# A change to a kernel

A Trainium2 kernel in raw Bass. Each change is traced through the code before it is run; then its result is given, and at the end why.

## The inputs

From the reference program:

~~~python
kernel_name = 'mk_gnn_preln_d4_gnn_r8_9f9e7b'
~~~

The reference program's inputs, by name, type and shape:

~~~text
x: float32 [512, 512]
src: int32 [16384]
dst: int32 [16384]
L0_gnn_Wq: float32 [512, 512]
L0_gnn_bq: float32 [512]
L0_gnn_Wk: float32 [512, 512]
L0_gnn_bk: float32 [512]
L0_gnn_Wv: float32 [512, 512]
L0_gnn_bv: float32 [512]
L0_gnn_Wo: float32 [512, 512]
L0_gnn_bo: float32 [512]
L0_gnn_W1: float32 [512, 1024]
L0_gnn_b1: float32 [1024]
L0_gnn_W2: float32 [1024, 512]
L0_gnn_b2: float32 [512]
L0_gnn_g1: float32 [512]
L0_gnn_be1: float32 [512]
L0_gnn_g2: float32 [512]
L0_gnn_be2: float32 [512]
L1_gnn_wc: float32 [512, 512]
L1_gnn_wn: float32 [512, 512]
L1_gnn_bias: float32 [512]
L2_gnn_gate_W: float32 [512, 4]
L2_gnn_gate_b: float32 [4]
L2_gnn_Wl: float32 [4, 2, 512, 512]
L2_gnn_bl: float32 [4, 2, 512]
L2_gnn_Wr: float32 [4, 2, 512, 512]
L3_gnn_W: float32 [512, 512]
L3_gnn_b: float32 [512]
~~~

## The kernel

This version passes the check below. Parts that the changes do not touch are left out, as marked.

~~~python
from contextlib import ExitStack
import numpy as np
import concourse.bass as bass
from concourse import mybir
from concourse.alu_op_type import AluOpType as ALU
ACT = mybir.ActivationFunctionType
F32 = mybir.dt.float32
F32R = mybir.dt.float32r
F16 = mybir.dt.float16
BF16 = mybir.dt.bfloat16
I32 = mybir.dt.int32
AX_X = mybir.AxisListType.X
P = 128
EPS = 1e-5
TOP_K = 2
def build(nc, d, out):
    N, D = d["x"].shape
    E = d["src"].shape[0]
    NT = N // P
    DT = D // P
    FT = 2 * D // P
    CH = E // P
    HEADS = 8
    HD = D // HEADS
    PAIRS = HEADS // 2
    EXPERTS = d["L2_gnn_gate_W"].shape[1]
    SCALE = float(HD) ** -0.5
    HN = N // 2
    STEPS = 2 * NT
    HALF = N // 2
    DIGIT = 6
    POOL_HEADS = 2
    UN = 8
    UW = 4
    ACT_CHUNKS = 4
    RING = 32
    SEGMENTS = CH // RING
    FAR = 2.0 ** 100
    W_SCALE = 2.0 ** 9
    assert N == D == 512 and NT == DT == 4 and HD == 64 and CH % RING == 0 and RING % UN == 0
    at = [-(-nc.sbuf_base // 32) * 32]
    def region(size):
        start = at[0]
        at[0] += size
        return start
    def place(name, shape, dt, offset):
        return nc.alloc_sbuf_tensor_at(name, shape, dt, offset=offset)
    MAT = NT * D * 4
# ... lines 49 to 54 left out
    h_sb = place("h_sb", [P, NT, D], F32, rH)
    T_hi = place("T_hi", [P, DT, N], F32R, rT)
    T_lo = place("T_lo", [P, DT, N], F32R, rT + MAT)
    ct_hi = place("ct_hi", [P, NT, N], F32R, rCT)
    ct_lo = place("ct_lo", [P, NT, N], F32R, rCT + MAT)
# ... lines 60 to 69 left out
    VZ = 3 * HD
# ... lines 71 to 74 left out
    c_hi = place("c_hi", [P, NT, N], F32R, rVZ)
# ... lines 76 to 107 left out
    def little(name, shape, dt=F32):
        start = small[0]
        size = int(np.prod(shape[1:])) * (2 if dt == BF16 else 4)
        small[0] += -(-size // 32) * 32
        return place(name, shape, dt, start)
# ... lines 113 to 142 left out
    ident = place("ident", [P, P], F32, region(P * 4))
# ... lines 144 to 148 left out
    def matrix(a, rows=slice(0, D), cols=slice(0, D)):
        return a[rows, cols].rearrange("(t p) n -> p t n", p=P)
# ... lines 151 to 155 left out
    FIRST_EXPERT = len(units)
# ... lines 157 to 160 left out
    (WQ, WK, WV, WO, W1A, W1B, W2A, W2B, WN, WC) = range(FIRST_EXPERT)
    W_LAST = len(units) - 1
# ... lines 163 to 166 left out
    LN0, LN1, LN2, LN3, LN4, LN5 = range(6)
# ... lines 168 to 170 left out
    def ln_no(k, t):
        return ln_order.index((k, t)) + 1
    out_order = [(k, t) for k in (LN0, LN3, LN4, LN5) for t in range(NT)]
    def ln_out_no(k, t):
        return out_order.index((k, t)) + 1
    T0, T1, T3, T4, T5 = range(5)
    def tr_no(k, t):
        return NT * k + t + 1
    ctx = ExitStack()
    with ctx:
        ps = ctx.enter_context(nc.psum_tensor("ps", [P, 8, 512], F32))
        def sem(name):
            return ctx.enter_context(nc.semaphore(name))
# ... lines 184 to 214 left out
        h_ready = sem("h_ready")
# ... lines 216 to 221 left out
        v_done, v_sum, v_hi_made, v_lo_made = sem("v_done"), sem("v_sum"), sem("v_hi_made"), sem("v_lo_made")
# ... lines 223 to 226 left out
        exp_done, prob_done, p_hi_made, p_lo_made = sem("exp_done"), sem("prob_done"), sem("p_hi_made"), sem("p_lo_made")
# ... lines 228 to 230 left out
        wo_done = sem("wo_done")
        c_tr, c_hi_made, c_lo_tr, c_lo_made = sem("c_tr"), sem("c_hi_made"), sem("c_lo_tr"), sem("c_lo_made")
# ... lines 233 to 235 left out
        beta_done, beta_hi_made, beta_lo_made = sem("beta_done"), sem("beta_hi_made"), sem("beta_lo_made")
        alpha_done, alpha_added = sem("alpha_done"), sem("alpha_added")
# ... lines 238 to 250 left out
        H_done, H_made, H_hi_made, H_lo_made = sem("H_done"), sem("H_made"), sem("H_hi_made"), sem("H_lo_made")
# ... lines 252 to 258 left out
        def k_bank(j):
            return (4, 5, 6, 0)[j]
        def f32(t):
            return t.bitcast(F32)
        SLOT_BANK = (4, 6, 2)
        def slot_bank(i, g):
            return SLOT_BANK[(2 * i + g) % 3]
        def score_of(i, h):
            half = h // 2 % 2
            return ps[:, slot_bank(i, h // 4) + h % 2, half * HN:(half + 1) * HN]
        def group_scores(i, g):
            bank = slot_bank(i, g)
            return ps[:, bank:bank + 2, :].rearrange("p b (w n) -> p w b n", w=2)
        def scores_by_column(bank, banks):
            return ps[:, bank:bank + banks, :].rearrange("p b (w n) -> p n b w", w=2)
        def attended():
            return ps[:, 0:2, :].rearrange("p b (w n) -> p (b w) n", w=2)
        def probabilities(engine, i, heads):
            e = e_two[i % 2][:, heads]
            return engine.tensor_tensor(e, e, rsum[:, i % 2:i % 2 + 1, :].to_broadcast(list(e.shape)), ALU.mult)
        @block.sync
        def _(sp):
            for t in range(NT):
                sp.dma_start(x_sb[:, t, :], d["x"][t * P:(t + 1) * P, :]).then_inc(x_in[t], 16)
            sp.dma_start(edge_i[:, 0, :], d["src"].rearrange("(p c) -> p c", p=P)).then_inc(edges_in, 16)
            sp.dma_start(edge_i[:, 1, :], d["dst"].rearrange("(p c) -> p c", p=P)).then_inc(edges_in, 16)
            row_free = {B2: (v_sum, NT), GAMMA2: (bo_added, NT), BETA2: (h_ready, NT), BIAS1: (h_ready, NT),
                        B3: (b2_added, NT)}
            def load_row(i):
                name, slot = rows_in[i]
                if i in row_free:
                    sp.wait_ge(*row_free[i])
                sp.dma_start(row[slot][:], d[name].unsqueeze(0).to_broadcast([P, D])).then_inc(row_in[slot], 16)
            def load_bl(e):
                if e >= 2:
                    sp.wait_ge(own_made, NT * (e - 1))
                sp.dma_start(row_bl[e % 2][:], d["L2_gnn_bl"][e, 1].unsqueeze(0).to_broadcast([P, D]))\
                  .then_inc(bl_in[e % 2], 16)
            def load_columns():
                with nc.allow_non_contiguous_dma("small per-partition vectors"):
                    for dst, src in ((bq, d["L0_gnn_bq"].rearrange("(j p) -> p j", p=P)),
                                     (bk, d["L0_gnn_bk"].rearrange("(j p) -> p j", p=P)),
                                     (b1[:], d["L0_gnn_b1"].rearrange("(j p) -> p j", p=P)),
                                     (gate_w[:], d["L2_gnn_gate_W"].rearrange("(t p) e -> p t e", p=P)),
                                     (gate_b[:], d["L2_gnn_gate_b"].unsqueeze(0).to_broadcast([P, EXPERTS]))):
                        sp.dma_start(dst, src).then_inc(cols_in, 16)
                    for e in range(EXPERTS):
                        sp.dma_start(bl0[:, e, :], d["L2_gnn_bl"][e, 0].rearrange("(j p) -> p j", p=P))\
                           .then_inc(cols_in, 16)
# ... lines 308 to 339 left out
            def split_lo(u):
                gp.wait_ge(hi_made, u + 1)
                if u >= 2:
                    gp.wait_ge(*w_spent[u - 2])
                s = u % 2
                first = gp.tensor_tensor(w_lo[s][:, 0:2], stage[s][:, 0:2], f32(w_hi[s][:, 0:2]), ALU.subtract)
                if u == WQ:
                    first.then_inc(lo_made, 1)
                    return
                gp.tensor_tensor(w_lo[s][:, 2:4], stage[s][:, 2:4], f32(w_hi[s][:, 2:4]), ALU.subtract)\
                  .then_inc(lo_made, 1)
            def rstd_of(k):
                for t in range(NT):
                    power(ln_no(k, t))
            def power(n):
                gp.wait_ge(ln_var, n)
                gp.tensor_tensor(rstd[:, n - 1:n], vareps[:, n - 1:n], half_neg, ALU.pow).then_inc(ln_rstd, 1)
            def add_row(i, t, target, done):
                slot = rows_in[i][1]
                if t == 0:
                    gp.wait_ge(row_in[slot], 16 * (1 + sum(s == slot for _, s in rows_in[:i])))
                ins = gp.tensor_tensor(target[:, t, :], target[:, t, :], row[slot][:], ALU.add)
                ins.then_inc(done, 1)
            def split_p_lo(i):
                for g in range(2):
                    gp.wait_ge(p_hi_made, 2 * i + g + 1)
                    if i >= 1:
                        gp.wait_ge(pv_done, 2 * i + g - 1)
                    heads = slice(g * HEADS // 2, (g + 1) * HEADS // 2)
                    gp.tensor_tensor(p_lo[:, heads], e_two[i % 2][:, heads], f32(p_hi[:, heads]),
                                     ALU.subtract).then_inc(p_lo_made, 1)
# ... lines 371 to 412 left out
        def _(act):
            def split_hi(u):
                act.wait_ge(stage_in[u % 2], 16 * (u // 2 + 1))
                if u >= 2:
                    act.wait_ge(*w_spent[u - 2])
                nc.scalar.activation(w_hi[u % 2][:], stage[u % 2][:], ACT.Copy).then_inc(hi_made, 1)
            def normalise(k, t, dst, src, func):
                n = ln_no(k, t)
                act.wait_ge(ln_scale, ln_out_no(k, t))
                nc.scalar.activation(dst[:, t, :], src[:, t, :], func, scale=rstd[:, n - 1:n],
                                     bias=shift[:, n - 1:n]).then_inc(ln_out, 1)
            def transposed_hi(k, bank, only=None):
                for t in range(NT) if only is None else [only]:
                    act.wait_ge(tr_done, tr_no(k, t))
                    nc.scalar.activation(T_hi[:, :, t * P:(t + 1) * P],
                                         ps[:, bank + t, :].rearrange("p (k n) -> p k n", k=DT),
                                         ACT.Copy).then_inc(tr_hi, 1)
            for t in range(NT):
                normalise(LN0, t, h_sb, x_sb, ACT.Relu)
            split_hi(WQ)
            def packed_one_hots(first, count):
                with act.Fori(0, count // UN) as g:
                    turn = g + first // UN
                    if first >= RING:
                        act.wait_ge(onehot_used, g + (first - RING) // UN + 1)
                    act.wait_ge(onehot_act, turn + 1)
                    for s in range(ACT_CHUNKS):
                        c = g * UN + (first + UN - ACT_CHUNKS + s)
                        last = nc.scalar.activation(distance[:, s, :], iota_n[:, 0:HALF], ACT.Abs,
                                                    bias=edge_neg[:, bass.ds(c, 1)])
                    last.then_inc(distance_made, 1)
                    act.wait_ge(distance_made, turn + 1)
                    slot = g * UN + (first % RING + UN - ACT_CHUNKS)
                    nc.scalar.activation(one_dst[:, bass.ds(slot, ACT_CHUNKS), :], distance[:], ACT.Relu, scale=-1.0,
                                         bias=one_col).then_inc(onehot_act, 1)
# ... lines 448 to 473 left out
            def exponentials(i):
                if i == 1:
                    act.wait_ge(v_lo_made, NT)
                for g in range(2):
                    if i >= 2:
                        act.wait_ge(p_lo_made, 2 * i + g - 3)
                    act.wait_ge(centred, 2 * i + g + 1)
                    heads = e_two[i % 2][:, g * HEADS // 2:(g + 1) * HEADS // 2]
                    nc.scalar.activation(heads.rearrange("p (w b) n -> p w b n", w=2), group_scores(i, g), ACT.Exp,
                                         scale=SCALE).then_inc(exp_done, 1)
            def attended_hi(half):
                act.wait_ge(pv_done, 2 * NT * (half + 1))
                nc.scalar.activation(T_hi[:, :, half * HN:(half + 1) * HN], attended(), ACT.Copy)\
                  .then_inc(att_hi_made, 1)
            exponentials(0)
            for i in range(STEPS):
                if i + 1 < STEPS:
                    exponentials(i + 1)
                for g in range(2):
# ... lines 493 to 496 left out
                        act.wait_ge(pv_done, 2 * i + g - 1)
                    heads = slice(g * HEADS // 2, (g + 1) * HEADS // 2)
                    nc.scalar.activation(p_hi[:, heads], e_two[i % 2][:, heads], ACT.Copy).then_inc(p_hi_made, 1)
                if i == NT:
                    attended_hi(0)
            attended_hi(1)
            for t in range(NT):
                act.wait_ge(c_tr, t + 1)
                nc.scalar.activation(c_hi[:, t, :], ps[:, t, :], ACT.Copy).then_inc(c_hi_made, 1)
            split_hi(W1B)
            transposed_hi(T1, 4)
            for j in range(FT):
                if j == DT:
                    split_hi(W2A)
                act.wait_ge(ff_done, j + 1)
                nc.scalar.activation(ff_hi[:, j, :], ps[:, j, :], ACT.Relu, bias=b1[:, j:j + 1])\
                  .then_inc(ff_hi_made, 1)
            split_hi(W2B)
            split_hi(WN)
            for t in range(NT):
                normalise(LN3, t, h_sb, x_sb, ACT.Relu)
                if t >= 1:
                    transposed_hi(T3, 4, t - 1)
            split_hi(WC)
            transposed_hi(T3, 4, NT - 1)
            for t in range(NT):
                act.wait_ge(beta_done, t + 1)
                nc.scalar.activation(R_hi[:, t, :], ps[:, t, :], ACT.Copy).then_inc(beta_hi_made, 1)
            split_hi(FIRST_EXPERT)
            split_hi(FIRST_EXPERT + 1)
            act.wait_ge(gamma_done, NT)
            for t in range(NT):
                normalise(LN4, t, h_sb, x_sb, ACT.Relu)
                act.wait_ge(ln_out, ln_out_no(LN4, t))
                nc.scalar.activation(R_hi[:, t, :], h_sb[:, t, :], ACT.Copy).then_inc(hr_hi_made, 1)
                if t >= 1:
                    transposed_hi(T4, 0, t - 1)
            transposed_hi(T4, 0, NT - 1)
            for j in range(DT):
                act.wait_ge(agg_sum, j + 1)
                nc.scalar.activation(agg_hi[:, j, :], tmp[:, j, :], ACT.Copy).then_inc(agg_hi_made, 1)
            act.wait_ge(gexp_ask, 1)
            nc.scalar.activation(gate[:], logit[:], ACT.Exp).then_inc(gexp_done, 1)
# ... lines 540 to 570 left out
        def _(v):
            order = [0]
            def link(ins):
                order[0] += 1
                ins.then_inc(dve, 1)
                v.wait_ge(dve, order[0])
            def norm_stats(k, t, src):
                n = ln_no(k, t)
                link(nc.vector.bn_stats(stats[:], src[:, t, :]))
                link(nc.vector.bn_aggr(moments[:, n - 1, :], stats[:]))
                nc.vector.tensor_scalar(vareps[:, n - 1:n], moments[:, n - 1, 1:2], EPS, None, ALU.add)\
                  .then_inc(ln_var, 1)
            def norm_shift(k, t):
                n = ln_no(k, t)
                v.wait_ge(ln_rstd, n)
                nc.vector.scalar_tensor_tensor(shift[:, n - 1:n], moments[:, n - 1, 0:1], -1.0, rstd[:, n - 1:n],
                                               ALU.mult, ALU.mult).then_inc(ln_scale, 1)
            def norm_scaled(k, t, gain, goal, base):
                n = ln_no(k, t)
                link(nc.vector.scalar_tensor_tensor(h_sb[:, t, :], h_sb[:, t, :], moments[:, n - 1, 0:1], gain[:],
                                                    ALU.subtract, ALU.mult))
                v.wait_ge(ln_rstd, n)
                return nc.vector.scalar_tensor_tensor(goal, h_sb[:, t, :], rstd[:, n - 1:n], base, ALU.mult, ALU.add)
            def wait_row(i):
                slot = rows_in[i][1]
                v.wait_ge(row_in[slot], 16 * (1 + sum(s == slot for _, s in rows_in[:i])))
                return row[slot]
            def transposed_lo(k, bank, t):
                v.wait_ge(tr_hi, tr_no(k, t))
                cols = slice(t * P, (t + 1) * P)
                nc.vector.tensor_tensor(T_lo[:, :, cols], ps[:, bank + t, :].rearrange("p (k n) -> p k n", k=DT),
                                        f32(T_hi[:, :, cols]), ALU.subtract).then_inc(tr_lo, 1)
            for t in range(NT):
                v.wait_ge(x_in[t], 16)
                norm_stats(LN0, t, x_sb)
                if t >= 1:
                    norm_shift(LN0, t - 1)
# ... lines 608 to 615 left out
            link(nc.vector.tensor_tensor(edge_w[:], upper[:, 0, :], upper[:, 1, :], ALU.mult))
            nc.vector.tensor_scalar(edge_neg[:], edge_m[:, 1, :], -1.0, None, ALU.mult).then_inc(onehot_act, 1)
            v.wait_ge(consts, 4)
            nc.vector.tensor_scalar(neg_ident[:], ident[:], -1.0, None, ALU.mult).then_inc(neg_made, 1)
            def packed_one_hots(first, count):
                with v.Fori(0, count // UN) as g:
                    if first >= RING:
                        v.wait_ge(onehot_used, g + (first - RING) // UN + 1)
                    for s in range(UN):
                        c = g * UN + (first + s)
                        slot = g * UN + (first % RING + s)
                        if s < UN - ACT_CHUNKS:
                            nc.vector.tensor_scalar(one_dst[:, bass.ds(slot, 1), :].squeeze(1), iota_n[:, 0:HALF],
                                                    edge_m[:, 1, bass.ds(c, 1)], None, ALU.is_equal)
                        last = nc.vector.tensor_scalar(one_src[:, bass.ds(slot, 1), :].squeeze(1), iota_n[:, 0:HALF],
                                                       edge_m[:, 0, bass.ds(c, 1)], edge_w[:, bass.ds(c, 1)],
                                                       ALU.is_equal, ALU.mult)
                    last.then_inc(onehot, 1)
            packed_one_hots(0, UN)
            v.wait_ge(hi_made, 1)
            nc.vector.tensor_tensor(w_lo[0][:, 2:4], stage[0][:, 2:4], f32(w_hi[0][:, 2:4]), ALU.subtract)\
              .then_inc(wq_rest_made, 1)
            for t in range(NT):
                transposed_lo(T0, 0, t)
            packed_one_hots(UN, RING // 2 - UN)
            packed_one_hots(RING // 2, RING // 2)
            v.wait_ge(cols_in, 16 * (5 + EXPERTS))
            for j in range(PAIRS):
                v.wait_ge(q_hi_made, j + 1)
                nc.vector.scalar_tensor_tensor(q_lo[:, j, :], ps[:, j, :], bq[:, j:j + 1], f32(q_hi[:, j, :]),
                                               ALU.add, ALU.subtract).then_inc(q_lo_made, 1)
            packed_one_hots(RING, RING)
# ... lines 648 to 652 left out
            packed_one_hots(3 * RING, RING)
            v.wait_ge(onehot_used, CH // UN)
            link(nc.vector.tensor_scalar(packed[:], ps[:, 7, :].rearrange("p (m n) -> p m n", m=2), W_SCALE, 2.0 ** 24,
                                         ALU.mult, ALU.min))
# ... lines 657 to 679 left out
                def whole_one_hots(s, c):
                    nc.vector.tensor_scalar(all_dst[:, s, :], iota_n[:], edge_f[:, 1, bass.ds(c, 1)], None,
                                            ALU.is_equal)
                    nc.vector.tensor_scalar(all_src[:, s, :], iota_n[:], edge_f[:, 0, bass.ds(c, 1)], None,
                                            ALU.is_equal).then_inc(all_onehot, 1)
# ... lines 685 to 717 left out
            def attended_lo(half):
                cols = slice(half * HN, (half + 1) * HN)
                v.wait_ge(att_hi_made, half + 1)
                nc.vector.tensor_tensor(T_lo[:, :, cols], attended(), f32(T_hi[:, :, cols]),
                                        ALU.subtract).then_inc(att_lo_made, 1)
# ... lines 723 to 728 left out
            for i in range(STEPS):
# ... lines 730 to 732 left out
                if i == NT + 1:
                    attended_lo(0)
                v.wait_ge(exp_done, 2 * (i + 1))
                r = rsum[:, i % 2, :]
                if i >= 2:
# ... lines 738 to 742 left out
                probabilities(nc.vector, i, slice(0, HEADS // 2)).then_inc(prob_done, 1)
                probabilities(nc.vector, i, slice(HEADS // 2, HEADS - POOL_HEADS)).then_inc(prob_done, 1)
            g1_row, be1_row = wait_row(GAMMA1), wait_row(BETA1)
            def h1_start(t):
                v.wait_ge(wo_done, t + 1)
                v.wait_ge(bo_added, t + 1)
                link(nc.vector.tensor_tensor(h_sb[:, t, :], ps[:, 4 + t, :], h_sb[:, t, :], ALU.add))
                norm_stats(LN1, t, h_sb)
            def h1_finish(t):
                norm_scaled(LN1, t, g1_row, h_sb[:, t, :], be1_row[:]).then_inc(h_ready, 1)
            h1_start(0)
            h1_start(1)
            attended_lo(1)
            h1_finish(0)
            h1_start(2)
            h1_finish(1)
            h1_start(3)
            h1_finish(2)
            transposed_lo(T1, 4, 0)
            h1_finish(3)
            for t in range(1, NT):
                transposed_lo(T1, 4, t)
            v.wait_ge(c_hi_made, NT)
            link(nc.vector.tensor_reduce(out_deg[:], f32(c_hi[:]), AX_X, ALU.add))
            for j in range(DT):
                v.wait_ge(ff_hi_made, j + 1)
                link(nc.vector.tensor_scalar(tmp[:, j, :], ps[:, j, :], b1[:, j:j + 1], 0.0, ALU.add, ALU.max))
                nc.vector.tensor_tensor(ff_lo[:, j, :], tmp[:, j, :], f32(ff_hi[:, j, :]),
# ... lines 771 to 777 left out
            with v.If(slow > 0):
                v.wait_ge(c_lo_tr, NT)
                nc.vector.tensor_copy(c_lo[:], ps[:, 4:8, :]).then_inc(c_lo_made, 1)
                v.wait_ge(c_lo_made, 1)
# ... lines 782 to 796 left out
            g2_row = wait_row(GAMMA2)
            def x1_finish(t):
                v.wait_ge(be2_added, t + 1)
                link(norm_scaled(LN2, t, g2_row, x_sb[:, t, :], x_sb[:, t, :]))
                norm_stats(LN3, t, x_sb)
            for t in range(NT):
                v.wait_ge(w2_done, t + 1)
                v.wait_ge(b2_added, t + 1)
                ins = nc.vector.tensor_tensor(h_sb[:, t, :], ps[:, t, :], h_sb[:, t, :], ALU.add)
                ins.then_inc(y2_read, 1)
                v.wait_ge(y2_read, t + 1)
                norm_stats(LN2, t, h_sb)
                if t >= 2:
                    norm_shift(LN3, t - 2)
                if t >= 1:
                    x1_finish(t - 1)
            norm_shift(LN3, NT - 2)
            transposed_lo(T3, 4, 0)
            x1_finish(NT - 1)
            norm_shift(LN3, NT - 1)
            for t in range(1, NT):
                transposed_lo(T3, 4, t)
            for t in range(NT):
                v.wait_ge(beta_hi_made, t + 1)
                nc.vector.tensor_tensor(R_lo[:, t, :], ps[:, t, :], f32(R_hi[:, t, :]), ALU.subtract)\
                  .then_inc(beta_lo_made, 1)
            v.wait_ge(cols_in, 16 * (5 + EXPERTS))
            link(nc.vector.tensor_copy(gw_hi[:], gate_w[:]))
            nc.vector.tensor_tensor(gw_lo[:], gate_w[:], f32(gw_hi[:]), ALU.subtract).then_inc(gate_split, 1)
            for t in range(NT):
                v.wait_ge(alpha_done, t + 1)
                v.wait_ge(bias1_added, t + 1)
                nc.vector.tensor_tensor(x_sb[:, t, :], ps[:, 4 + t, :], x_sb[:, t, :], ALU.add)\
                  .then_inc(alpha_added, 1)
            v.wait_ge(alpha_added, NT)
            def row_lo(t):
                v.wait_ge(hr_hi_made, t + 1)
                nc.vector.tensor_tensor(R_lo[:, t, :], h_sb[:, t, :], f32(R_hi[:, t, :]), ALU.subtract)\
                  .then_inc(hr_lo_made, 1)
# ... lines 836 to 855 left out
            def over_experts(a):
                return a[:].unsqueeze(2).to_broadcast([P, NT, EXPERTS])
# ... lines 858 to 900 left out
                def add_expert(t):
                    v.wait_ge(expert_out, NT * e + t + 1)
                    ins = nc.vector.tensor_tensor(x_sb[:, t, :], x_sb[:, t, :], part[:, t, :], ALU.add)
                    ins.then_inc(x3_made, 1)
                    if e == EXPERTS - 1:
                        v.wait_ge(x3_made, NT * e + t + 1)
                        norm_stats(LN5, t, x_sb)
# ... lines 908 to 931 left out
            def finish(t):
                v.wait_ge(last_relu, t + 1)
                nc.vector.scalar_tensor_tensor(x_sb[:, t, :], tmp[:, t, :], no_edge_nan[:, t:t + 1], x_sb[:, t, :],
                                               ALU.add, ALU.add).then_inc(x4_made, 1)
# ... lines 936 to 942 left out
        def _(pe):
            def mm3(goal, a_hi, a_lo, b_hi, b_lo, start, stop, **kw):
                nc.tensor.matmul(goal, a_hi, b_hi, start=start, stop=False, **kw)
                nc.tensor.matmul(goal, a_hi, b_lo, start=False, stop=False, **kw)
                return nc.tensor.matmul(goal, a_lo, b_hi, start=False, stop=stop, **kw)
            def weights(u):
                pe.wait_ge(lo_made, u + 1)
                return w_hi[u % 2], w_lo[u % 2]
            def col(t):
                return slice(t * P, (t + 1) * P)
            def transposes(bank, t):
                for j in range(DT):
                    last = nc.tensor.transpose(ps[:, bank + t, col(j)], h_sb[:, t, col(j)], ident[:])
                last.then_inc(tr_done, 1)
            def rows_tile(bank, t, w, done):
                for k in range(DT):
                    last = mm3(ps[:, bank + t, :], T_hi[:, k, col(t)], T_lo[:, k, col(t)], w[0][:, k, :],
                               w[1][:, k, :], k == 0, k == DT - 1)
                last.then_inc(done, 1)
            def sums_over_edges(bank, counts_hi, counts_lo, r_hi, r_lo, ready, value, together, done):
                def products(k, t):
                    goal = ps[:, bank + t, :]
                    nc.tensor.matmul(goal, counts_hi[:, k, col(t)], r_hi[:, k, :], start=k == 0, stop=False)
                    return nc.tensor.matmul(goal, counts_hi[:, k, col(t)], r_lo[:, k, :], start=False,
                                            stop=k == NT - 1)
                for k in range(together):
                    pe.wait_ge(ready, value + k + 1)
                    for t in range(NT):
                        products(k, t)
                    if k == 0:
                        with pe.If(slow > 0):
                            pe.wait_ge(ready, value + NT)
                            for t in range(NT):
                                for kk in range(NT):
                                    nc.tensor.matmul(ps[:, bank + t, :], counts_lo[:, kk, col(t)], r_hi[:, kk, :],
                                                     start=False, stop=False, skip_group_check=True)
                pe.wait_ge(ready, value + NT)
                for t in range(NT):
                    for k in range(together, NT):
                        last = products(k, t)
                    last.then_inc(done, 1)
            def count_segment(n):
                with pe.Fori(0, RING // UN) as g:
                    pe.wait_ge(onehot, g + (n * (RING // UN) + 1))
                    pe.wait_ge(onehot_act, g + (n * (RING // UN) + 2))
                    for s in range(UN):
                        rows = one_src[:, bass.ds(g * UN + s, 1), :].squeeze(1)
                        for m in range(2):
                            cols = one_dst[:, bass.ds(g * UN + s, 1), m * P:(m + 1) * P].squeeze(1)
                            last = nc.tensor.matmul(ps[:, 7, m * HALF:(m + 1) * HALF], cols, rows,
                                                    start=False, stop=False, skip_group_check=True)
                    last.then_inc(onehot_used, 1)
            for t in range(NT):
                pe.wait_ge(ln_out, ln_out_no(LN0, t))
                pe.wait_ge(consts, 4)
                transposes(0, t)
            pe.wait_ge(zero_made, 1)
            nc.tensor.matmul(ps[:, 7, :], zeros[:, 0:P], zeros[:], start=True, stop=False, skip_group_check=True)
            pe.wait_ge(tr_lo, tr_no(T0, NT - 1))
            hi, lo = weights(WQ)
            pe.wait_ge(wq_rest_made, 1)
            for j in range(DT):
# ... lines 1005 to 1017 left out
            count_segment(1)
            count_segment(2)
            pe.wait_ge(q_lo_made, PAIRS)
            pe.wait_ge(k_lo_made, PAIRS)
            w = weights(WV)
            for t in range(NT // 2):
                rows_tile(0, t, w, v_done)
            count_segment(3)
            for t in range(NT // 2, NT):
                rows_tile(0, t, w, v_done)
            pe.wait_ge(total_ask, 1)
            nc.tensor.matmul(ps[0:1, 7, 0:1], checked[:, 0:1], one_col, start=True, stop=True).then_inc(total_done, 1)
            pe.wait_ge(flag_made, 1)
            slow = pe.value_load(slow_flag[0:1, 0:1], min_val=0, max_val=1)
            with pe.If(slow > 0):
                def count(slot, value, start):
                    pe.wait_ge(all_onehot, value)
                    for t in range(NT):
                        last = nc.tensor.matmul(ps[:, 4 + t, :], all_dst[:, slot, col(t)], all_src[:, slot, :],
                                                start=start, stop=False, skip_group_check=True)
                    last.then_inc(all_used, 1)
# ... lines 1039 to 1044 left out
            def twice(a):
                return a.unsqueeze(1).to_broadcast([P, 2, HN])
            def scores(i, g):
                mt, half, n = i % NT, i // NT, 2 * i + g
                if n == 0:
                    pe.wait_ge(neg_made, 1)
                    pe.wait_ge(ct_ready, 1)
                elif n == 2:
                    pe.wait_ge(v_sum, NT)
                elif n > 2:
                    pe.wait_ge(exp_done, n - 2)
                q = slice(half * HN, (half + 1) * HN)
                for b in range(2):
                    nc.tensor.matmul(ps[:, slot_bank(i, g) + b, :], neg_ident[:], twice(no_edge[:, mt, q]),
                                     start=True, stop=False, skip_group_check=True)
                for h in range(4 * g, 4 * g + 4):
                    rows, j = slice(HD * (h % 2), HD * (h % 2 + 1)), h // 2
                    last = mm3(score_of(i, h), k_hi[rows, j, col(mt)], k_lo[rows, j, col(mt)], q_hi[rows, j, q],
                               q_lo[rows, j, q], False, False, skip_group_check=True)
                if g:
                    last.then_inc(score_done, 1)
            def centre(i, g):
                pe.wait_ge(max_done, i + 1)
                for b in range(2):
                    last = nc.tensor.matmul(ps[:, slot_bank(i, g) + b, :], neg_ident[:], twice(m_bf[:]), start=False,
                                            stop=True, skip_group_check=True)
                last.then_inc(centred, 1)
            def values(i, part_no):
                mt = i % NT
                if i == 0:
                    pe.wait_ge(v_lo_made, NT)
                    pe.wait_ge(vz_zero, 2)
                if i == NT:
                    pe.wait_ge(att_lo_made, 1)
                pe.wait_ge(p_lo_made, 2 * i + part_no + 1)
                for h in range(4 * part_no, 4 * part_no + 4):
                    cols = slice(HD * (h % 2), HD * (h % 2) + P)
                    goal = ps[:, h // 4, (h // 2 % 2) * HN:(h // 2 % 2 + 1) * HN]
                    last = mm3(goal, vz_hi[:, mt, h // 2, cols], vz_lo[:, mt, h // 2, cols], p_hi[:, h, :],
                               p_lo[:, h, :], mt == 0 and h % 4 == 0, mt == NT - 1 and h % 4 == 3,
                               skip_group_check=True)
                last.then_inc(pv_done, 1)
            scores(0, 0)
            scores(0, 1)
            scores(1, 0)
            for i in range(STEPS):
                centre(i, 0)
                centre(i, 1)
                if i >= 2:
                    values(i - 2, 0)
                if i + 1 < STEPS:
                    scores(i + 1, 1)
                if i >= 2:
                    values(i - 2, 1)
                if i + 2 < STEPS:
                    scores(i + 2, 0)
            values(STEPS - 2, 0)
            values(STEPS - 2, 1)
            pe.wait_ge(exp_done, 2 * STEPS)
            w = weights(WO)
            for t in range(NT // 2):
                rows_tile(4, t, w, wo_done)
            values(STEPS - 1, 0)
            values(STEPS - 1, 1)
            pe.wait_ge(att_lo_made, 2)
            for t in range(NT // 2, NT):
                rows_tile(4, t, w, wo_done)
            def count_transposes(src, bank, done):
                for s in range(NT):
                    for t in range(NT):
                        last = nc.tensor.transpose(ps[:, bank + s, col(t)], f32(src[:, t, col(s)]), ident[:])
                    last.then_inc(done, 1)
            count_transposes(ct_hi, 0, c_tr)
            for t in range(NT):
                pe.wait_ge(h_ready, t + 1)
                transposes(4, t)
            for j in range(DT):
                pe.wait_ge(c_hi_made, j + 1)
            hi, lo = weights(W1A)
            for half in range(2):
                pe.wait_ge(tr_lo, tr_no(T1, 2 * half + 1))
                n = slice(half * HN, (half + 1) * HN)
                for j in range(DT):
                    for k in range(DT):
                        last = mm3(ps[:, j, n], hi[:, k, col(j)], lo[:, k, col(j)], T_hi[:, k, n], T_lo[:, k, n],
                                   half == 0 and k == 0, k == DT - 1, skip_group_check=True)
                    if half:
# ... lines 1132 to 1138 left out
            for half in range(2):
                hi, lo = weights(W2A + half)
                pe.wait_ge(ff_lo_made, DT * (half + 1))
                for t in range(NT):
                    for k in range(DT):
                        f = half * DT + k
                        last = mm3(ps[:, t, :], ff_hi[:, f, col(t)], ff_lo[:, f, col(t)], hi[:, k, :],
                                   lo[:, k, :], f == 0, f == FT - 1)
                    last.then_inc(w2_done if half else w2_half_done, 1)
                if half == 0:
                    with pe.If(slow > 0):
                        pe.wait_ge(ff_lo_made, FT)
                        count_transposes(ct_lo, 4, c_lo_tr)
                        pe.wait_ge(c_lo_made, 1)
                    pe.wait_ge(diag_made, NT)
                    pe.wait_ge(ones_made, 1)
                    for t in range(NT):
                        last = nc.tensor.matmul(ps[:, 4, col(t)], ones[:], tmp[:, t, 0:P], start=True, stop=True)
                    last.then_inc(deg_done, 1)
            pe.wait_ge(deg_made, 1)
            w = weights(WN)
            for t in range(NT):
                pe.wait_ge(ln_out, ln_out_no(LN3, t))
                transposes(4, t)
                if t >= 1:
                    pe.wait_ge(tr_lo, tr_no(T3, t - 1))
                    pe.wait_ge(y2_read, t)
                    rows_tile(0, t - 1, w, beta_done)
            pe.wait_ge(tr_lo, tr_no(T3, NT - 1))
            pe.wait_ge(y2_read, NT)
            rows_tile(0, NT - 1, w, beta_done)
            w = weights(WC)
            for t in range(NT):
                rows_tile(4, t, w, alpha_done)
            pe.wait_ge(beta_lo_made, NT)
            sums_over_edges(0, ct_hi, ct_lo, R_hi, R_lo, beta_lo_made, 0, 1, gamma_done)
            pe.wait_ge(alpha_added, NT)
            for k in range(NT):
                pe.wait_ge(ln_out, ln_out_no(LN4, k))
                transposes(0, k)
                pe.wait_ge(hr_lo_made, k + 1)
                for j in range(DT):
                    goal = ps[:, 4 + j, :]
                    nc.tensor.matmul(goal, R_hi[:, k, col(j)], c_hi[:, k, :], start=k == 0, stop=False)
                    last = nc.tensor.matmul(goal, R_lo[:, k, col(j)], c_hi[:, k, :], start=False, stop=k == NT - 1)
                    if k == NT - 1:
# ... lines 1185 to 1232 left out
                pe.wait_ge(z_lo_made, NT * (e + 1))
                sums_over_edges(4, c_hi, c_lo, z_hi, z_lo, z_lo_made, NT * e, 1, near_done)
            pe.wait_ge(own_made, NT * EXPERTS)
            w = weights(W_LAST)
            for t in range(NT):
                pe.wait_ge(ln_out, ln_out_no(LN5, t))
                transposes(0, t)
                if t >= 1:
                    pe.wait_ge(tr_lo, tr_no(T5, t - 1))
                    pe.wait_ge(expert_sum, NT * (EXPERTS - 1) + t)
                    rows_tile(4, t - 1, w, H_done)
            pe.wait_ge(tr_lo, tr_no(T5, NT - 1))
            rows_tile(4, NT - 1, w, H_done)
            sums_over_edges(0, c_hi, c_lo, R_hi, R_lo, H_lo_made, 0, 2, last_done)
_INS = ["x", "src", "dst",
        *(f"L0_gnn_{n}" for n in ("Wq", "bq", "Wk", "bk", "Wv", "bv", "Wo", "bo", "W1", "b1", "W2", "b2", "g1",
                                  "be1", "g2", "be2")),
        "L1_gnn_wc", "L1_gnn_wn", "L1_gnn_bias",
        *(f"L2_gnn_{n}" for n in ("gate_W", "gate_b", "Wl", "bl", "Wr")), "L3_gnn_W", "L3_gnn_b"]
def kernel(**inputs):
# ... lines 1253 to 1256 left out
    for name in _INS:
        a = np.ascontiguousarray(inputs[name])
        arrays[f"in_{name}"] = a
        d[name] = nc.dram_tensor(f"in_{name}", a.shape, mybir.dt.from_np(a.dtype), kind="ExternalInput").ap()
    out = nc.dram_tensor("out", arrays["in_x"].shape, F32, kind="ExternalOutput").ap()
# ... lines 1262 to 1265 left out
~~~

## The check

Each version is built for the chip and then run in the instruction-level simulator with its race detector on. The run must end, and the outputs must be finite and agree with the reference within bounds. A version can fail by a data race, a semaphore race, a deadlock, NaN or inf, wrong values, a read of memory that it has not written, or a refusal by the build. The simulator fills memory that was never written with NaN and refuses most reads of bytes that still belong to an earlier tile. The race detector takes semaphore waits and drains, with what follows from them, as order. Queue order serves between TensorE's matmuls and transposes, except in the row-tile case below; on another engine it does not order a compute instruction's write after an earlier compute instruction's read, whatever the distance. It also counts as data races, when nothing orders them, two engines on one PSUM bank and 32-partition quadrant, reads included; two matmuls from different row tiles of one tiling mode into one bank and quadrant; and two Pool instructions in which different Q7 cores both read or both write the same 16 partitions, the cores being counted from each operand's start partition. A wait on an engine's compute instruction covers its earlier compute instructions. Most reads of SBUF or PSUM bytes last written under another tensor's name are refused, padding included.

## Change 1, to the kernel above

~~~diff
--- before.py
+++ after.py
@@ -174,6 +174,7 @@
     def ln_out_no(k, t):
         return out_order.index((k, t)) + 1
     T0, T1, T3, T4, T5 = range(5)
+    C_ROWS = (2, 3, 0, 1)
     def tr_no(k, t):
         return NT * k + t + 1
     ctx = ExitStack()
@@ -271,6 +272,8 @@
             return ps[:, bank:bank + 2, :].rearrange("p b (w n) -> p w b n", w=2)
         def scores_by_column(bank, banks):
             return ps[:, bank:bank + banks, :].rearrange("p b (w n) -> p n b w", w=2)
+        def wo_bank(t):
+            return (6, 7, 4, 5)[t]
         def attended():
             return ps[:, 0:2, :].rearrange("p b (w n) -> p (b w) n", w=2)
         def probabilities(engine, i, heads):
@@ -424,8 +427,9 @@
             def transposed_hi(k, bank, only=None):
                 for t in range(NT) if only is None else [only]:
                     act.wait_ge(tr_done, tr_no(k, t))
+                    place_of = wo_bank(t) if k == T1 else bank + t
                     nc.scalar.activation(T_hi[:, :, t * P:(t + 1) * P],
-                                         ps[:, bank + t, :].rearrange("p (k n) -> p k n", k=DT),
+                                         ps[:, place_of, :].rearrange("p (k n) -> p k n", k=DT),
                                          ACT.Copy).then_inc(tr_hi, 1)
             for t in range(NT):
                 normalise(LN0, t, h_sb, x_sb, ACT.Relu)
@@ -500,11 +504,14 @@
                 if i == NT:
                     attended_hi(0)
             attended_hi(1)
-            for t in range(NT):
-                act.wait_ge(c_tr, t + 1)
-                nc.scalar.activation(c_hi[:, t, :], ps[:, t, :], ACT.Copy).then_inc(c_hi_made, 1)
+            for t in range(NT // 2):
+                transposed_hi(T1, None, t)
+            for n, s in enumerate(C_ROWS):
+                act.wait_ge(c_tr, n + 1)
+                nc.scalar.activation(c_hi[:, s, :], ps[:, s, :], ACT.Copy).then_inc(c_hi_made, 1)
+            for t in range(NT // 2, NT):
+                transposed_hi(T1, None, t)
             split_hi(W1B)
-            transposed_hi(T1, 4)
             for j in range(FT):
                 if j == DT:
                     split_hi(W2A)
@@ -598,7 +605,8 @@
             def transposed_lo(k, bank, t):
                 v.wait_ge(tr_hi, tr_no(k, t))
                 cols = slice(t * P, (t + 1) * P)
-                nc.vector.tensor_tensor(T_lo[:, :, cols], ps[:, bank + t, :].rearrange("p (k n) -> p k n", k=DT),
+                place_of = wo_bank(t) if k == T1 else bank + t
+                nc.vector.tensor_tensor(T_lo[:, :, cols], ps[:, place_of, :].rearrange("p (k n) -> p k n", k=DT),
                                         f32(T_hi[:, :, cols]), ALU.subtract).then_inc(tr_lo, 1)
             for t in range(NT):
                 v.wait_ge(x_in[t], 16)
@@ -631,14 +639,12 @@
                                                        edge_m[:, 0, bass.ds(c, 1)], edge_w[:, bass.ds(c, 1)],
                                                        ALU.is_equal, ALU.mult)
                     last.then_inc(onehot, 1)
-            packed_one_hots(0, UN)
             v.wait_ge(hi_made, 1)
             nc.vector.tensor_tensor(w_lo[0][:, 2:4], stage[0][:, 2:4], f32(w_hi[0][:, 2:4]), ALU.subtract)\
               .then_inc(wq_rest_made, 1)
             for t in range(NT):
                 transposed_lo(T0, 0, t)
-            packed_one_hots(UN, RING // 2 - UN)
-            packed_one_hots(RING // 2, RING // 2)
+            packed_one_hots(0, RING)
             v.wait_ge(cols_in, 16 * (5 + EXPERTS))
             for j in range(PAIRS):
                 v.wait_ge(q_hi_made, j + 1)
@@ -746,22 +752,23 @@
             def h1_start(t):
                 v.wait_ge(wo_done, t + 1)
                 v.wait_ge(bo_added, t + 1)
-                link(nc.vector.tensor_tensor(h_sb[:, t, :], ps[:, 4 + t, :], h_sb[:, t, :], ALU.add))
+                link(nc.vector.tensor_tensor(h_sb[:, t, :], ps[:, wo_bank(t), :], h_sb[:, t, :], ALU.add))
                 norm_stats(LN1, t, h_sb)
             def h1_finish(t):
                 norm_scaled(LN1, t, g1_row, h_sb[:, t, :], be1_row[:]).then_inc(h_ready, 1)
             h1_start(0)
             h1_start(1)
+            h1_finish(0)
+            h1_finish(1)
             attended_lo(1)
-            h1_finish(0)
+            transposed_lo(T1, None, 0)
+            transposed_lo(T1, None, 1)
             h1_start(2)
-            h1_finish(1)
             h1_start(3)
             h1_finish(2)
-            transposed_lo(T1, 4, 0)
             h1_finish(3)
-            for t in range(1, NT):
-                transposed_lo(T1, 4, t)
+            transposed_lo(T1, None, 2)
+            transposed_lo(T1, None, 3)
             v.wait_ge(c_hi_made, NT)
             link(nc.vector.tensor_reduce(out_deg[:], f32(c_hi[:]), AX_X, ALU.add))
             for j in range(DT):
@@ -804,18 +811,20 @@
                 v.wait_ge(b2_added, t + 1)
                 ins = nc.vector.tensor_tensor(h_sb[:, t, :], ps[:, t, :], h_sb[:, t, :], ALU.add)
                 ins.then_inc(y2_read, 1)
+                if t >= 2:
+                    norm_shift(LN3, t - 2)
                 v.wait_ge(y2_read, t + 1)
                 norm_stats(LN2, t, h_sb)
-                if t >= 2:
-                    norm_shift(LN3, t - 2)
-                if t >= 1:
+                if 1 <= t < NT - 1:
                     x1_finish(t - 1)
+            transposed_lo(T3, 4, 0)
+            x1_finish(NT - 2)
+            transposed_lo(T3, 4, 1)
             norm_shift(LN3, NT - 2)
-            transposed_lo(T3, 4, 0)
             x1_finish(NT - 1)
+            transposed_lo(T3, 4, 2)
             norm_shift(LN3, NT - 1)
-            for t in range(1, NT):
-                transposed_lo(T3, 4, t)
+            transposed_lo(T3, 4, 3)
             for t in range(NT):
                 v.wait_ge(beta_hi_made, t + 1)
                 nc.vector.tensor_tensor(R_lo[:, t, :], ps[:, t, :], f32(R_hi[:, t, :]), ALU.subtract)\
@@ -952,11 +961,11 @@
                 return slice(t * P, (t + 1) * P)
             def transposes(bank, t):
                 for j in range(DT):
-                    last = nc.tensor.transpose(ps[:, bank + t, col(j)], h_sb[:, t, col(j)], ident[:])
+                    last = nc.tensor.transpose(ps[:, bank, col(j)], h_sb[:, t, col(j)], ident[:])
                 last.then_inc(tr_done, 1)
             def rows_tile(bank, t, w, done):
                 for k in range(DT):
-                    last = mm3(ps[:, bank + t, :], T_hi[:, k, col(t)], T_lo[:, k, col(t)], w[0][:, k, :],
+                    last = mm3(ps[:, bank, :], T_hi[:, k, col(t)], T_lo[:, k, col(t)], w[0][:, k, :],
                                w[1][:, k, :], k == 0, k == DT - 1)
                 last.then_inc(done, 1)
             def sums_over_edges(bank, counts_hi, counts_lo, r_hi, r_lo, ready, value, together, done):
@@ -995,7 +1004,7 @@
             for t in range(NT):
                 pe.wait_ge(ln_out, ln_out_no(LN0, t))
                 pe.wait_ge(consts, 4)
-                transposes(0, t)
+                transposes(t, t)
             pe.wait_ge(zero_made, 1)
             nc.tensor.matmul(ps[:, 7, :], zeros[:, 0:P], zeros[:], start=True, stop=False, skip_group_check=True)
             pe.wait_ge(tr_lo, tr_no(T0, NT - 1))
@@ -1021,10 +1030,10 @@
             pe.wait_ge(k_lo_made, PAIRS)
             w = weights(WV)
             for t in range(NT // 2):
-                rows_tile(0, t, w, v_done)
+                rows_tile(t, t, w, v_done)
             count_segment(3)
             for t in range(NT // 2, NT):
-                rows_tile(0, t, w, v_done)
+                rows_tile(t, t, w, v_done)
             pe.wait_ge(total_ask, 1)
             nc.tensor.matmul(ps[0:1, 7, 0:1], checked[:, 0:1], one_col, start=True, stop=True).then_inc(total_done, 1)
             pe.wait_ge(flag_made, 1)
@@ -1088,6 +1097,10 @@
             scores(0, 1)
             scores(1, 0)
             for i in range(STEPS):
+                if i == STEPS - 1:
+                    w = weights(WO)
+                    pe.wait_ge(exp_done, 2 * STEPS - 2)
+                    rows_tile(wo_bank(0), 0, w, wo_done)
                 centre(i, 0)
                 centre(i, 1)
                 if i >= 2:
@@ -1100,28 +1113,31 @@
                     scores(i + 2, 0)
             values(STEPS - 2, 0)
             values(STEPS - 2, 1)
+            rows_tile(wo_bank(1), 1, w, wo_done)
+            def count_transposes(src, bank, s, done):
+                for t in range(NT):
+                    last = nc.tensor.transpose(ps[:, bank, col(t)], f32(src[:, t, col(s)]), ident[:])
+                last.then_inc(done, 1)
             pe.wait_ge(exp_done, 2 * STEPS)
-            w = weights(WO)
-            for t in range(NT // 2):
-                rows_tile(4, t, w, wo_done)
+            for s in C_ROWS[:2]:
+                count_transposes(ct_hi, s, s, c_tr)
             values(STEPS - 1, 0)
             values(STEPS - 1, 1)
+            for t in range(NT // 2):
+                pe.wait_ge(h_ready, t + 1)
+                transposes(wo_bank(t), t)
             pe.wait_ge(att_lo_made, 2)
+            for s in C_ROWS[2:]:
+                count_transposes(ct_hi, s, s, c_tr)
             for t in range(NT // 2, NT):
-                rows_tile(4, t, w, wo_done)
-            def count_transposes(src, bank, done):
-                for s in range(NT):
-                    for t in range(NT):
-                        last = nc.tensor.transpose(ps[:, bank + s, col(t)], f32(src[:, t, col(s)]), ident[:])
-                    last.then_inc(done, 1)
-            count_transposes(ct_hi, 0, c_tr)
-            for t in range(NT):
-                pe.wait_ge(h_ready, t + 1)
-                transposes(4, t)
-            for j in range(DT):
-                pe.wait_ge(c_hi_made, j + 1)
+                rows_tile(wo_bank(t), t, w, wo_done)
+            pe.wait_ge(c_hi_made, NT)
             hi, lo = weights(W1A)
             for half in range(2):
+                if half:
+                    for t in range(NT // 2, NT):
+                        pe.wait_ge(h_ready, t + 1)
+                        transposes(wo_bank(t), t)
                 pe.wait_ge(tr_lo, tr_no(T1, 2 * half + 1))
                 n = slice(half * HN, (half + 1) * HN)
                 for j in range(DT):
@@ -1148,7 +1164,8 @@
                 if half == 0:
                     with pe.If(slow > 0):
                         pe.wait_ge(ff_lo_made, FT)
-                        count_transposes(ct_lo, 4, c_lo_tr)
+                        for s in range(NT):
+                            count_transposes(ct_lo, 4 + s, s, c_lo_tr)
                         pe.wait_ge(c_lo_made, 1)
                     pe.wait_ge(diag_made, NT)
                     pe.wait_ge(ones_made, 1)
@@ -1159,23 +1176,23 @@
             w = weights(WN)
             for t in range(NT):
                 pe.wait_ge(ln_out, ln_out_no(LN3, t))
-                transposes(4, t)
+                transposes(4 + t, t)
                 if t >= 1:
                     pe.wait_ge(tr_lo, tr_no(T3, t - 1))
                     pe.wait_ge(y2_read, t)
-                    rows_tile(0, t - 1, w, beta_done)
+                    rows_tile(t - 1, t - 1, w, beta_done)
             pe.wait_ge(tr_lo, tr_no(T3, NT - 1))
             pe.wait_ge(y2_read, NT)
-            rows_tile(0, NT - 1, w, beta_done)
+            rows_tile(NT - 1, NT - 1, w, beta_done)
             w = weights(WC)
             for t in range(NT):
-                rows_tile(4, t, w, alpha_done)
+                rows_tile(4 + t, t, w, alpha_done)
             pe.wait_ge(beta_lo_made, NT)
             sums_over_edges(0, ct_hi, ct_lo, R_hi, R_lo, beta_lo_made, 0, 1, gamma_done)
             pe.wait_ge(alpha_added, NT)
             for k in range(NT):
                 pe.wait_ge(ln_out, ln_out_no(LN4, k))
-                transposes(0, k)
+                transposes(k, k)
                 pe.wait_ge(hr_lo_made, k + 1)
                 for j in range(DT):
                     goal = ps[:, 4 + j, :]
@@ -1236,13 +1253,13 @@
             w = weights(W_LAST)
             for t in range(NT):
                 pe.wait_ge(ln_out, ln_out_no(LN5, t))
-                transposes(0, t)
+                transposes(t, t)
                 if t >= 1:
                     pe.wait_ge(tr_lo, tr_no(T5, t - 1))
                     pe.wait_ge(expert_sum, NT * (EXPERTS - 1) + t)
-                    rows_tile(4, t - 1, w, H_done)
+                    rows_tile(3 + t, t - 1, w, H_done)
             pe.wait_ge(tr_lo, tr_no(T5, NT - 1))
-            rows_tile(4, NT - 1, w, H_done)
+            rows_tile(3 + NT, NT - 1, w, H_done)
             sums_over_edges(0, c_hi, c_lo, R_hi, R_lo, H_lo_made, 0, 2, last_done)
 _INS = ["x", "src", "dst",
         *(f"L0_gnn_{n}" for n in ("Wq", "bq", "Wk", "bk", "Wv", "bv", "Wo", "bo", "W1", "b1", "W2", "b2", "g1",
~~~

### Trace

1. Hunks in order:
- `C_ROWS = (2, 3, 0, 1)`: order of count-transpose banks.
- `wo_bank(t)`: banks 6, 7, 4, 5.
- ACT `transposed_hi`: T1 reads `wo_bank(t)`.
- ACT after attention: T1 tiles 0, 1, then `c_hi` rows 2, 3, 0, 1, then T1 tiles 2, 3, then `split_hi(W1B)`.
- DVE `transposed_lo`: T1 reads `wo_bank(t)`.
- DVE one-hots: one call `packed_one_hots(0, RING)` after the T0 low parts.
- DVE `h1_start`: reads `wo_bank(t)`; finishes 0 and 1 precede `attended_lo(1)`.
- DVE LN2/LN3: `norm_shift` moves up; T3 low parts are interleaved with `x1_finish` and `norm_shift`.
- PE `transposes` and `rows_tile`: take the absolute bank.
- PE: WO tile 0 enters step 7 of the score loop, tile 1 follows `values(6, 1)`; count transposes are split; T1 tiles 2, 3 move into W1A's second half.
- PE later callers: pass bank plus t.

2. One-hots. Do the counts hold? The old calls made 1 + 1 + 2 = 4 increments of `onehot`; the new loop makes 32 / 8 = 4. First trip fills slots 0..7, third 16..23, last 24..31. `first = 0` takes no `onehot_used` wait. Slots agree with `slot = g * UN + (first % RING + s)`. The T0 low parts now placed ahead need `tr_hi`; ACT's printed one-hot code for this ring needs `onehot_act` and `distance_made`, not `onehot`. ACT's T0 calls and PE's first count segment are left out, so that part is not judged.

3. WO tile 0 in bank 6. Who still uses bank 6? Group n = 2i + g uses `SLOT_BANK[n % 3]`: n = 13 gives banks 6, 7; n = 14 gives 2, 3; n = 15 gives 4, 5. At i = 7, `exp_done >= 14` means groups 0..13 are exponentiated, so ACT is out of 6 and 7. `centre(6, ·)` waited `max_done >= 7`, which orders DVE's maximum over group 13, though the lines that take the maximum are left out. Nothing after n = 15 returns to bank 6.

4. WO's operand. Tiles 0 and 1 read `T_hi` and `T_lo` columns 0..255, half 0. PE passed `att_lo_made >= 1` in `values(4, 0)` at i = 6, and `attended_lo` itself waits for `att_hi_made`. Both halves of the operand exist. `weights(WO)` needs `lo_made >= 4` before `centre(7, 0)`; where ACT and Pool split WO is left out, so no finding rests on it.

5. `c_hi` lies at `rVZ`, over the value matrices. PE signals `c_tr` 1 and 2 before `values(7, ·)` reads them. Can ACT overwrite them early? ACT first runs `attended_hi(1)`, which waits `pv_done >= 16`, the last values increment. The overwrite comes after the last read. Banks 2 and 3 are free because PE waited `exp_done >= 16`; banks 0 and 1 are written after `att_lo_made >= 2`, and that low part followed ACT's read.

6. T1. PE transposes tiles 0, 1 into banks 6, 7 after `h_ready` 1 and 2, which follow DVE's reads of those banks. ACT's write of `T_hi` columns 0..255 waits on `tr_done` 5 and 6, later on PE than WO tiles 0 and 1. WO tiles 2, 3 read columns 256..511 in banks 4, 5. W1A half 0 waits `tr_lo >= 6`; DVE makes 5 and 6 before `h1_start(2)`, so no cycle shows there. Half 1 transposes tiles 2, 3 and waits `tr_lo >= 8`, with ACT reaching them after the four `c_hi` copies. Pool's order around LN1 is left out.

7. The absolute-bank callers. LN5 uses `rows_tile(3 + t, t - 1)`: t = 1 gives 4, t = 3 gives 6, the last gives `3 + NT` = 7. LN3 gives 0..2 and then 3. Count transposes of `ct_lo` give 4..7. All match the old banks.

8. LN3 shift counts. `out_order` numbers LN0 as 1..4 and LN3 as 5..8. DVE calls `norm_shift(LN3, 0)` at t = 2 (`ln_scale` 5) and `norm_shift(LN3, 1)` at t = 3 (6). Order of statistics is unchanged: LN2 tiles 0, 1, LN3 0, LN2 2, LN3 1, LN2 3, then LN3 2 and LN3 3. Moving the shift ahead of LN2's statistics waits on an earlier `ln_rstd`, so no inversion appears.

9. First T3 low part. After the loop, DVE runs `transposed_lo(T3, 4, 0)`, waiting `tr_hi >= tr_no(2, 0)` = 9. ACT makes 9 in trip t = 1, after `normalise(LN3, 1)`, which needs `ln_scale >= 6`. That is already there. PE has transposed tile 0 after `ln_out` 5. This one is satisfied. DVE then runs `x1_finish(2)`, giving LN3 tile 2 its statistics but no shift.

10. Second T3 low part: is `tr_hi` 10 reachable at that point? DVE's next line is `transposed_lo(T3, 4, 1)`, whose first act is `v.wait_ge(tr_hi, tr_no(k, t))` with 4 * 2 + 1 + 1 = 10. ACT's loop is unchanged:
- `normalise(LN3, t, h_sb, x_sb, ACT.Relu)`
- `if t >= 1: transposed_hi(T3, 4, t - 1)`

So tile 1's high part comes in trip t = 2, behind `normalise(LN3, 2)`. That call waits `ln_scale >= ln_out_no(LN3, 2)` = 7. Increment 7 is `norm_shift(LN3, NT - 2)`, which DVE issues after `transposed_lo(T3, 4, 1)`.

11. Can another increment break the circle? `tr_hi` is 4 after T0, 8 after T1 and 9 after tile 0; the next increment in ACT's printed order is the blocked one. `ln_scale` is 4 after LN0 and 6 here; the count must be exact for `normalise`'s numbering to mean anything. PE has done T3 tile 1's transpose (`ln_out` 6) and cannot help, as it waits for `ln_out` 7. The old order shifted LN3 tile 2 before any T3 low part, so this cycle is new. The last pair repeats it: tile 2's low part needs ACT's trip t = 3, behind shift 3, issued later.

12. Weighing. The attention and T1 moves close on printed waits, with some Pool and weight-split lines unseen. The LN3 tail has DVE waiting for `tr_hi` 10 and ACT waiting for `ln_scale` 7, each held by the other on every schedule and for any data. No earlier certain fault was found. The forecast is a deadlock in the LN3 section.

Verdict before the run: it deadlocks (chance of passing: 3 in 100).

### Result

The version deadlocked.

~~~text
DeadlockException: Deadlock detected!
simulate(): machine quiescent with 21 timeline(s) still parked — deadlock:
  core 0 I-195: parked on SemWait { wait: SyncWait { sync_type: semaphore, id: 115, ant_name: Some("lo_made"), wait_mode: sem_ge_imm, wait_value: Some(10), wait_reg: None }, receive_overhead_ns: 0 }
  core 0 I-2389: parked on SemWait { wait: SyncWait { sync_type: semaphore, id: 142, ant_name: Some("tr_hi"), wait_mode: sem_ge_imm, wait_value: Some(10), wait_reg: None }, receive_overhead_ns: 7 }
  core 0 I-403: parked on SemWait { wait: SyncWait { sync_type: semaphore, id: 136, ant_name: Some("ln_var"), wait_mode: sem_ge_imm, wait_value: Some(16), wait_reg: None }, receive_overhead_ns: 35 }
  core 0 I-4627: parked on SemWait { wait: SyncWait { sync_type: semaphore, id: 139, ant_name: Some("ln_out"), wait_mode: sem_ge_imm, wait_value: Some(7), wait_reg: None }, receive_overhead_ns: 29 }
[cut]
~~~

## Trying a fix

Steps 10 and 11 found this. I-2389 parked on `tr_hi` 10 is `transposed_lo(T3, 4, 1)`; I-4627 on `ln_out` 7 is PE's tile 2. Both low parts need their shifts first. I-403 on `ln_var` 16 shows fifteen statistics arrived. The message is cut.

~~~diff
--- before.py
+++ after.py
@@ -820,9 +820,9 @@
             transposed_lo(T3, 4, 0)
             x1_finish(NT - 2)
+            norm_shift(LN3, NT - 2)
             transposed_lo(T3, 4, 1)
-            norm_shift(LN3, NT - 2)
             x1_finish(NT - 1)
+            norm_shift(LN3, NT - 1)
             transposed_lo(T3, 4, 2)
-            norm_shift(LN3, NT - 1)
             transposed_lo(T3, 4, 3)
             for t in range(NT):
~~~

`ln_scale` 7 now precedes the wait for `tr_hi` 10, and 8 precedes the wait for 11, so ACT's trips 2 and 3 can run. The statistics keep their order and no count changes. Tile 3's low part needs only `split_hi(WC)` and PE's last transpose. The risk is a race or wrong value that the deadlock hid, in the attention or T1 moves; their printed waits look sufficient. Chance of passing: 88 in 100.

The patched version passed the check.

The run confirms the circle is gone and that nothing behind it fails the check; the patched version was not run on a chip. It cures the fault, giving up only the place of low parts 1 and 2 ahead of shifts 2 and 3. ScalarE's LN3 loop order is another place to mend.

## Why change 1 failed

A blocking wait holds every later instruction of its queue, so an increment issued behind a wait cannot help to satisfy it. Before the change, `norm_shift(LN3, NT - 2)` preceded every T3 low part, and `norm_shift(LN3, NT - 1)` preceded parts 1 to 3. The Trainium skill's hang page names unsatisfiable semaphore waits as a cause of hangs, so a chip would be expected to stall too.

The trace in hindsight. Steps 10 and 11 decided it, with the right queue positions. The failing run reached LN3, so the one-hot reordering, the WO tiles inside the score loop and the T1 split block no engine before it. The patched version keeps them and passes, which answers steps 2, 4 and 6 for the simulator, where Pool, weight-split and first-segment lines were left out. The second circle named in step 11, low part 2 against shift 3, lay in the same order; the patch reordered both pairs at once, so no run met it alone.

To carry over. When a wait is moved ahead of an increment in one engine's queue, follow the increments that the wait counts back through the other engines' queues, and check whether any wait on that way, as in an earlier line of the same loop trip, needs the increment now issued later.
